# Filler matmuls on the tensor engine to hold its clock up through the waits of the attention and feed-forward phases

A Trainium2 kernel in raw Bass, reviewed for correctness before it was run.

## The reference

~~~python
import numpy as np
import jax
import jax.numpy as jnp
def _softmax(x, axis=-1):
    return jax.nn.softmax(x, axis=axis)
def _gelu(x):
    return jax.nn.gelu(x, approximate=True)
def _silu(x):
    return jax.nn.silu(x)
def _sigmoid(x):
    return jax.nn.sigmoid(x)
def _layernorm(x, axis=-1, eps=1e-05):
    m = jnp.mean(x, axis=axis, keepdims=True)
    v = jnp.var(x, axis=axis, keepdims=True)
    return (x - m) / jnp.sqrt(v + eps)
def _scatter_add(tgt, idx, src, axis=0):
    return tgt.at[idx].add(src)
def _segment_sum(src, seg, n):
    return jax.ops.segment_sum(src, seg, n)
kernel_name = 'mk_sandwich_d1_jaxref_r4_7f2b18'
def setup_inputs(seed: int=0):
    np.random.seed(seed)
    _w = jnp.asarray
    def _L0_attn_setup():
        import jax, jax.numpy as jnp
        import numpy as np
        B, N, DIM = (4, 1024, 256)
        H, M = (16, 64)
        HD = DIM // H
        def iterative_inv(mat, n_iter=6):
            m = mat.shape[-1]
            I = jnp.eye(m, dtype=mat.dtype)
            K = mat
            denom = jnp.max(jnp.sum(K, axis=-2), axis=-1)[:, :, None, None]
            V = jnp.swapaxes(K, -1, -2) / denom
            for _ in range(n_iter):
                KV = jnp.matmul(K, V)
                V = jnp.matmul(0.25 * V, 13 * I - jnp.matmul(KV, 15 * I - jnp.matmul(KV, 7 * I - KV)))
            return V
        def _reference_tuple_inner(x, w_qkv, w_proj):
            b, n, c = x.shape
            qkv = (x @ w_qkv).reshape(b, n, 3, H, HD)
            qkv = jnp.transpose(qkv, (2, 0, 3, 1, 4))
            Q, K, V = (qkv[0], qkv[1], qkv[2])
            Q = Q / jnp.asarray(HD ** 0.5, dtype=Q.dtype)
            Q_l = Q.reshape(b, H, M, n // M, HD).mean(axis=-2)
            K_l = K.reshape(b, H, M, n // M, HD).mean(axis=-2)
            kernel1 = jax.nn.softmax(jnp.einsum('bhnd,bhmd->bhnm', Q, K_l), axis=-1)
            kernel2 = jax.nn.softmax(jnp.einsum('bhmd,bhkd->bhmk', Q_l, K_l), axis=-1)
            kernel3 = jax.nn.softmax(jnp.einsum('bhmd,bhnd->bhmn', Q_l, K), axis=-1)
            SV = jnp.matmul(jnp.matmul(kernel1, iterative_inv(kernel2)), jnp.matmul(kernel3, V))
            SV = jnp.transpose(SV, (0, 2, 1, 3)).reshape(b, n, c)
            out = SV @ w_proj
            return (out, SV)
        key = jax.random.key(seed)
        k1, k2, k3 = jax.random.split(key, 3)
        x = jax.random.normal(k1, (B, N, DIM), dtype=jnp.float32)
        w_qkv = jax.random.normal(k2, (DIM, 3 * DIM), dtype=jnp.float32) * 0.02
        w_proj = jax.random.normal(k3, (DIM, DIM), dtype=jnp.float32) * 0.02
        return {'x': x, 'w_qkv': w_qkv, 'w_proj': w_proj}
    _L0_attn_in = _L0_attn_setup()
    def _L0_ffn_setup():
        import jax, jax.numpy as jnp
        import numpy as np
        E = 8
        D = 256
        DO = 256
        R = 64
        H = 64
        B, T = (8, 512)
        key = jax.random.key(seed)
        ks = jax.random.split(key, 12)
        s = lambda k, shape, fan: jax.random.normal(k, shape, jnp.float32) / np.sqrt(fan)
        return {'x': jax.random.normal(ks[0], (B, T, D), jnp.float32), 'W_base': s(ks[1], (D, DO), D), 'b_base': jnp.zeros((DO,), jnp.float32), 'Wd1': s(ks[2], (E, D, H), D), 'bd1': jnp.zeros((E, H), jnp.float32), 'Wd2': s(ks[3], (E, H, D), H), 'bd2': jnp.zeros((E, D), jnp.float32), 'Wa_down': s(ks[4], (E, D, R), D), 'ba_down': jnp.zeros((E, R), jnp.float32), 'Wa_up': s(ks[5], (E, R, DO), R), 'ba_up': jnp.zeros((E, DO), jnp.float32)}
    _L0_ffn_in = _L0_ffn_setup()
    _d = {'L0_attn_x': _L0_attn_in['x'], 'L0_attn_w_qkv': _L0_attn_in['w_qkv'], 'L0_attn_w_proj': _L0_attn_in['w_proj'], 'L0_ffn_W_base': _L0_ffn_in['W_base'], 'L0_ffn_b_base': _L0_ffn_in['b_base'], 'L0_ffn_Wd1': _L0_ffn_in['Wd1'], 'L0_ffn_bd1': _L0_ffn_in['bd1'], 'L0_ffn_Wd2': _L0_ffn_in['Wd2'], 'L0_ffn_bd2': _L0_ffn_in['bd2'], 'L0_ffn_Wa_down': _L0_ffn_in['Wa_down'], 'L0_ffn_ba_down': _L0_ffn_in['ba_down'], 'L0_ffn_Wa_up': _L0_ffn_in['Wa_up'], 'L0_ffn_ba_up': _L0_ffn_in['ba_up']}
    _x0 = _d['L0_attn_x']
    _d['L0_attn_x'] = jax.random.normal(jax.random.fold_in(jax.random.key(seed), 1), (16, 1024, 256), dtype=_x0.dtype)
    del _x0
    return _d
def reference(L0_attn_x, L0_attn_w_qkv, L0_attn_w_proj, L0_ffn_W_base, L0_ffn_b_base, L0_ffn_Wd1, L0_ffn_bd1, L0_ffn_Wd2, L0_ffn_bd2, L0_ffn_Wa_down, L0_ffn_ba_down, L0_ffn_Wa_up, L0_ffn_ba_up):
    def _L0_attn_ref(x, w_qkv, w_proj):
        import jax, jax.numpy as jnp
        import numpy as np
        B, N, DIM = (4, 1024, 256)
        H, M = (16, 64)
        HD = DIM // H
        def iterative_inv(mat, n_iter=6):
            m = mat.shape[-1]
            I = jnp.eye(m, dtype=mat.dtype)
            K = mat
            denom = jnp.max(jnp.sum(K, axis=-2), axis=-1)[:, :, None, None]
            V = jnp.swapaxes(K, -1, -2) / denom
            for _ in range(n_iter):
                KV = jnp.matmul(K, V)
                V = jnp.matmul(0.25 * V, 13 * I - jnp.matmul(KV, 15 * I - jnp.matmul(KV, 7 * I - KV)))
            return V
        def _reference_tuple_inner(x, w_qkv, w_proj):
            b, n, c = x.shape
            qkv = (x @ w_qkv).reshape(b, n, 3, H, HD)
            qkv = jnp.transpose(qkv, (2, 0, 3, 1, 4))
            Q, K, V = (qkv[0], qkv[1], qkv[2])
            Q = Q / jnp.asarray(HD ** 0.5, dtype=Q.dtype)
            Q_l = Q.reshape(b, H, M, n // M, HD).mean(axis=-2)
            K_l = K.reshape(b, H, M, n // M, HD).mean(axis=-2)
            kernel1 = jax.nn.softmax(jnp.einsum('bhnd,bhmd->bhnm', Q, K_l), axis=-1)
            kernel2 = jax.nn.softmax(jnp.einsum('bhmd,bhkd->bhmk', Q_l, K_l), axis=-1)
            kernel3 = jax.nn.softmax(jnp.einsum('bhmd,bhnd->bhmn', Q_l, K), axis=-1)
            SV = jnp.matmul(jnp.matmul(kernel1, iterative_inv(kernel2)), jnp.matmul(kernel3, V))
            SV = jnp.transpose(SV, (0, 2, 1, 3)).reshape(b, n, c)
            out = SV @ w_proj
            return (out, SV)
        return _reference_tuple_inner(x, w_qkv, w_proj)[0]
    def _L0_ffn_ref(x, W_base, b_base, Wd1, bd1, Wd2, bd2, Wa_down, ba_down, Wa_up, ba_up):
        import jax, jax.numpy as jnp
        import numpy as np
        E = 8
        D = 256
        DO = 256
        R = 64
        H = 64
        B, T = (8, 512)
        base = jnp.einsum('btd,do->bto', x, W_base) + b_base
        h = jax.nn.relu(jnp.einsum('btd,edh->ebth', x, Wd1) + bd1[:, None, None, :])
        recon = jnp.einsum('ebth,ehd->ebtd', h, Wd2) + bd2[:, None, None, :]
        losses = jnp.mean((recon - x[None]) ** 2, axis=(2, 3))
        idx = jnp.argmin(losses, axis=0)
        a = jax.nn.relu(jnp.einsum('btd,bdr->btr', x, Wa_down[idx]) + ba_down[idx][:, None, :])
        adapter_out = jnp.einsum('btr,bro->bto', a, Wa_up[idx]) + ba_up[idx][:, None, :]
        return base + adapter_out
    x = L0_attn_x
    x = x + _layernorm(_L0_attn_ref(_layernorm(x, axis=-1), L0_attn_w_qkv, L0_attn_w_proj), axis=-1)
    x = x + _layernorm(_L0_ffn_ref(_layernorm(x, axis=-1), L0_ffn_W_base, L0_ffn_b_base, L0_ffn_Wd1, L0_ffn_bd1, L0_ffn_Wd2, L0_ffn_bd2, L0_ffn_Wa_down, L0_ffn_ba_down, L0_ffn_Wa_up, L0_ffn_ba_up), axis=-1)
    return x
_drawn_inputs = setup_inputs
def setup_inputs(seed=0):
    import zlib
    import numpy as np
    out = dict(_drawn_inputs(seed))
    spreads = {'L0_ffn_b_base': (0.0, 0.1),
     'L0_ffn_bd1': (0.0, 0.1),
     'L0_ffn_bd2': (0.0, 0.1),
     'L0_ffn_ba_down': (0.0, 0.1),
     'L0_ffn_ba_up': (0.0, 0.1)}
    factors = {}
    for name, (base, spread) in spreads.items():
        noise = np.random.default_rng([zlib.crc32(name.encode()), seed]).standard_normal(out[name].shape)
        drawn = base * np.exp(spread * noise) if base else spread * noise
        out[name] = jnp.asarray(drawn.astype(out[name].dtype))
    for name, factor in factors.items():
        out[name] = (out[name] * factor).astype(out[name].dtype)
    return out
~~~

## The kernel before

This version passed the check below.

Parts that the change does not touch are left out, as marked.

~~~python
from contextlib import ExitStack
import concourse.bass as bass
from concourse import mybir
F32 = mybir.dt.float32
F16 = mybir.dt.float16
U32 = mybir.dt.uint32
ALU = mybir.AluOpType
ACT = mybir.ActivationFunctionType
AX = mybir.AxisListType
class Signal:
    def __init__(self, sem, per_batch, unit=1):
        self.sem, self.per_batch, self.unit = sem, per_batch, unit
    def at(self, batch, events):
        return (batch * self.per_batch + events) * self.unit
def first(batch):
    return isinstance(batch, int) and batch == 0
def sandwich_kernel(nc, x, w_qkv, w_proj, W_base, b_base, Wd1, bd1, Wd2, bd2, Wa_down, ba_down, Wa_up, ba_up, out):
    B, N, C = x.shape
    P = 128
    T = N // P
    KC = C // P
    HEADS, M = 16, 64
    D = C // HEADS
    PAIRS = HEADS // 2
    GROUP = N // M
    NE, _, HID = Wd1.shape
    EP = NE // 2
    EH = NE * HID
    HALF = N // 2
    EPS = 1e-5
    TINY = 1e-15
    FOLD = 128.0
    XA = M + D
    HD2 = 2 * D
    GP = P // HD2
    GR = P + C + P
    ESLOTS = 8
    SHIFT = 1.0
    ctx = ExitStack()
    with ctx:
        def sb(name, shape, dt=F32):
            return ctx.enter_context(nc.sbuf_tensor(name, shape, dt))
        def sig(name, per_batch, unit=1):
            return Signal(ctx.enter_context(nc.semaphore(name)), per_batch, unit)
# ... lines 45 to 87 left out
        QS = sb("QS", [P, PAIRS, N], F16)
        KS = sb("KS", [P, PAIRS, N], F16)
# ... lines 90 to 93 left out
        LB = sb("LB", [P, 2, 2, 2, P], F16)
        LC = sb("LC", [P, 2, 2, M], F16)
        V = sb("V", [P, T, PAIRS, HD2])
        E = sb("E", [P, ESLOTS, HALF])
# ... lines 98 to 109 left out
        X = sb("X", [P, PAIRS, XA])
# ... lines 111 to 116 left out
        Z = sb("Z", [P, 3, PAIRS, D])
# ... lines 118 to 121 left out
        H = sb("H", [P, 2, T, EH], F16)
# ... lines 123 to 134 left out
        ringA = [ctx.enter_context(nc.psum_tensor(f"ringA{i}", [P, 512], F32)) for i in range(3)]
        ringF = [ctx.enter_context(nc.psum_tensor(f"ringF{i}", [P, 512], F32)) for i in range(2)]
        NS = [ctx.enter_context(nc.psum_tensor(f"NS{i}", [P, 512], F32)) for i in range(2)]
        KV = ctx.enter_context(nc.psum_tensor("KV", [P, 512], F32))
        USES_A = ([("pk", k) for k in range(4)] + [("kl", 0), ("ql", 0)] + [("pv", k) for k in range(2)]
# ... lines 140 to 147 left out
        AHEAD = ("pl",)
        USES_F = ([("xs", 0)] + [("h", k) for k in range(T)] + [("gr", k) for k in range(EP)] + [("ls", 0)]
# ... lines 150 to 187 left out
        s_apart = ctx.enter_context(nc.semaphore("apart"))
# ... lines 189 to 270 left out
        N_LOADS = 1 + KC * 2 + 1 + 1 + 6
        block = ctx.enter_context(nc.Block())
        POOL_FOLD = 3
        POOL_EARLY = 16
        POOL_ATTN = 21
        POOL_CONSTS = 34
        POOL_DONE = POOL_CONSTS + 14
        DVE_QKV_MAX = 2
        DVE_QKV_ROWS = 4
        DVE_QKV = 12
        DVE_FFN_SUMS = 14
        DVE_FFN_MAX = 15
        DVE_FFN_ROWS = 17
        DVE_FFN_SCALES = 22
# ... lines 285 to 288 left out
        def _(sp):
# ... lines 290 to 304 left out
            def first_transposes():
                for g in range(2):
                    sp.wait_ge(xlo.sem, xlo.at(0, g + 1))
                    sp.dma_start_transpose(xT[:, 4 * g:4 * g + 4, :, :, :].rearrange("p t a k n -> p (t a k) n"),
                                           xin16[:, 4 * g:4 * g + 4, :].rearrange("p t c -> p (t c)")).then_inc(xt_in.sem, 16)
            sp.wait_ge(s_setp.sem, POOL_ATTN)
            sp.dma_start(KlB[96:128, :, :], KlB[0:4 * PAIRS, :, :]).then_inc(s_const.sem, 16)
# ... lines 312 to 326 left out
            def transposes(b):
# ... lines 328 to 332 left out
                for g in range(2):
                    sp.wait_ge(xlo.sem, xlo.at(b, g + 1))
                    sp.sem_inc(s_apart, 1)
                    sp.dma_start_transpose(xT[:, 4 * g:4 * g + 4, :, :, :].rearrange("p t a k n -> p (t a k) n"),
                                           xin16[:, 4 * g:4 * g + 4, :].rearrange("p t c -> p (t c)")).then_inc(xt_in.sem, 16)
            def transposes2(b):
                if b > 0:
# ... lines 340 to 351 left out
            def body(b, more):
                if more:
                    sp.wait_ge(full["pl"].sem, full["pl"].at(b, 1))
                    sp.sem_inc(s_apart, 1)
                    sp.wait_ge(xt_in.sem, xt_in.at(b, 2))
                    sp.sem_inc(s_apart, 1)
                    sp.dma_start(xin[:, :, :], tok(x[b + 1, :, :])).then_inc(x_in.sem, 16)
                for j in range(4):
# ... lines 360 to 367 left out
                    S = KS if j < 2 else QS
# ... lines 369 to 391 left out
        def _(pool):
# ... lines 393 to 468 left out
            G = T // 2
# ... lines 470 to 493 left out
            def norm2(b):
# ... lines 495 to 500 left out
                for g in range(2):
                    pool.wait_ge(x2hi.sem, x2hi.at(b, g + 1))
                    pool.sem_inc(s_apart, 1)
                    pool.tensor_tensor(x16[:, g * G:(g + 1) * G, 1, :], yout[:, g * G:(g + 1) * G, :],
# ... lines 505 to 514 left out
            def body(b, more):
                if not first(b):
                    norm2(b - 1)
                if more:
                    norm1(b + 1)
                if first(b):
                    ffn_weights()
                else:
# ... lines 523 to 534 left out
        def _(act):
            A = nc.scalar.activation
# ... lines 537 to 580 left out
            def kernel2_transposed(b):
                for q in range(2):
                    act.wait_ge(k2t_full.sem, k2t_full.at(b, q + 1))
                    A(K2Tc[:, 4 * q:4 * q + 4, :], NS[1 - q][:, 0:4 * M].rearrange("p (a m) -> p a m", a=4), ACT.Copy)\
                        .then_inc(k2t_blk.sem, 1)
            def fold_rows3(b):
# ... lines 587 to 601 left out
            def ns_copy(b, k):
                for q in range(2):
                    act.wait_ge(ns_b.sem, ns_b.at(b, 2 * k + q + 1))
                    A(T1[:, 4 * q:4 * q + 4, :], NS[q][:, 0:4 * XA].rearrange("p (a n) -> p a n", a=4), ACT.Copy)\
                        .then_inc(ns_t.sem, 1)
            def attn_out(b, ks):
# ... lines 608 to 610 left out
            def halves2(b, groups):
                if not first(b):
                    act.wait_ge(full["gr"].sem, full["gr"].at(b - 1, EP))
                for g in groups:
                    act.wait_ge(xn2.sem, xn2.at(b, 4 * g + 4))
                    A(x16[:, 4 * g:4 * g + 4, 0, :], yout[:, 4 * g:4 * g + 4, :], ACT.Copy).then_inc(x2hi.sem, 1)
            def sums2(b):
                A(xsum[:, :], take(b, "xs", 0)[:, 0:KC], ACT.Copy).then_inc(freed["xs"].sem, 1)
# ... lines 619 to 648 left out
            def body(b, more):
                ffn = not first(b)
                staged(b, (0, 1))
                landmarks(b)
# ... lines 653 to 676 left out
                for k in range(5):
                    ns_copy(b, k)
                    if ffn and k == 4:
                        adapter(b - 1)
                    if first(b) and k == 0:
                        act.wait_ge(s_setpe.sem, 1)
                        for c in range(KC):
# ... lines 684 to 692 left out
                if ffn:
                    for k in range(4):
                        ffn_out(b - 1, k)
                if first(b):
                    ffn_reduction()
                for k in range(ESLOTS, 2 * ESLOTS):
# ... lines 699 to 718 left out
        def _(pe):
            MM = nc.tensor.matmul
            TR = nc.tensor.transpose
# ... lines 722 to 747 left out
                    for q in range(EP):
                        for k in range(KC):
                            MM(ringF[0][:, q * P:(q + 1) * P], f_w2T[:, k, q, :], f_w2T[:, k, q, :], start=k == 0, stop=k == KC - 1)
                    for q in range(EP):
                        for k in range(KC):
                            MM(ringF[1][:, q * NE:(q + 1) * NE], f_w2T[:, k, q, :], b2T[:, k, :], start=k == 0, stop=k == KC - 1)
                    pe.wait_ge(s_set.sem, DVE_FFN_MAX)
                    TR(ringF[1][0:4, P:2 * P], amax[:, 0:4], identf[:, :])
                    for k in range(KC):
                        ins = MM(ringF[1][0:1, 64:64 + NE], onesf[:, 0:1], b2s[:, k, :], start=k == 0, stop=k == KC - 1)
                    ins.then_inc(s_setpe.sem, 1)
                elif part == 3:
                    pe.wait_ge(s_set.sem, DVE_FFN_ROWS)
                    MM(ringF[1][:, 80:84], mxb, identf[0:4, 0:4], start=True, stop=True).then_inc(s_setpe.sem, 1)
            pe.wait_ge(s_set.sem, DVE_QKV_MAX)
            TR(ringF[0][0:4, 0:P], amax[:, 0:4], identf[:, :]).then_inc(s_qkvpe.sem, 1)
            pe.wait_ge(s_set.sem, DVE_QKV_ROWS)
            MM(ringF[1][:, 80:84], mxb, identf[0:4, 0:4], start=True, stop=True).then_inc(s_qkvpe.sem, 1)
            PASSES = ((0, 0), (1, 0), (0, 1))
            def three(dst, left, right):
                n = 0
                for k in range(KC):
                    for a, c in PASSES:
                        ins = MM(dst, left(a, k), right(c, k), start=n == 0, stop=n == 3 * KC - 1)
                        n += 1
                return ins
            def done(ins, kind):
                ins.then_inc(full[kind].sem, 1)
            def get(b, kind, k):
                reader, batch, events = last_reader(b, kind, k)
                if not (isinstance(batch, int) and batch < 0):
                    pe.wait_ge(reader.sem, reader.at(batch, events))
                return bank(kind, k)
            def pool_tokens(b):
                pe.wait_ge(xhi.sem, xhi.at(b, 2))
                pe.wait_ge(xlo.sem, xlo.at(b, 2))
                ps = get(b, "pl", 0)
                for k in range(KC):
                    for t in range(T):
                        for h in range(2):
                            ins = MM(ps[:, k * M + 8 * t:k * M + 8 * t + 8],
                                     xin16[:, t, h * C + k * P:h * C + (k + 1) * P], pool16[:, :],
                                     start=h == 0, stop=h == 1)
                done(ins, "pl")
            def landmark_stacks(b):
                pe.wait_ge(freed["kl"].sem, freed["kl"].at(b, 1))
                for k in range(2):
                    ps = get(b, "lk", k)
                    for i in range(2):
                        q = 2 * k + i
                        for a, part in enumerate((0, 0, 1)):
                            ins = MM(ps[32 * a:32 * a + 32, i * 2 * P:(i + 1) * 2 * P], ident[:, 32 * q:32 * q + 32],
                                     LB[:, 0, part, :, :].rearrange("p g n -> p (g n)"), start=True, stop=True)
                    done(ins, "lk")
                ps = get(b, "lk", 2)
                for q in range(4):
                    for a, part in enumerate((0, 1, 0)):
                        ins = MM(ps[32 * a:32 * a + 32, q * P:(q + 1) * P], ident[:, 32 * q:32 * q + 32],
                                 LC[:, part, :, :].rearrange("p g m -> p (g m)"), start=True, stop=True)
                done(ins, "lk")
                pe.wait_ge(freed["ql"].sem, freed["ql"].at(b, 1))
                for k in range(2):
                    ps = get(b, "lq", k)
                    for i in range(2):
                        q = 2 * k + i
                        for a, part in enumerate((0, 0, 1)):
                            ins = MM(ps[32 * a:32 * a + 32, i * 2 * P:(i + 1) * 2 * P], ident[:, 32 * q:32 * q + 32],
                                     LB[:, 1, part, :, :].rearrange("p g n -> p (g n)"), start=True, stop=True)
                    done(ins, "lq")
            def tokens(b, ks):
                for k in ks:
                    j, h = k // 2, k % 2
                    c0 = (C if j < 2 else 0) + (j % 2) * P
                    ps = get(b, "pk", k)
                    if k == 0 and first(b):
                        pe.wait_ge(freed["pl"].sem, freed["pl"].at(0, 1))
                    done(three(ps[:, :], lambda a, kc: wqkv[:, a, kc, c0:c0 + P],
                               lambda a, kc: xT[:, 4 * h:4 * h + 4, a, kc, :]), "pk")
            def values(b, ks):
                for k in ks:
                    ps = get(b, "pv", k)
                    for i in range(2):
                        t = 2 * k + i
                        ins = three(ps[:, i * C:(i + 1) * C], lambda a, kc: xT[:, t, a, kc, :],
                                    lambda a, kc: wqkv[:, a, kc, 2 * C:3 * C])
                    done(ins, "pv")
            def project(b):
                pe.wait_ge(xt_in.sem, xt_in.at(b, 2))
                tokens(b, range(4))
                pe.wait_ge(freed["pl"].sem, freed["pl"].at(b, 1))
                for kind, c0 in (("kl", C), ("ql", 0)):
                    ps = get(b, kind, 0)
                    for g in range(2):
                        ins = three(ps[:, g * M:(g + 1) * M], lambda a, kc: wqkv[:, a, kc, c0 + g * P:c0 + (g + 1) * P],
                                    lambda a, kc: xlT[:, a, kc, :])
                    done(ins, kind)
                values(b, (0, 1))
                landmark_stacks(b)
            def kernel2_scores(b):
                pe.wait_ge(freed["lk"].sem, freed["lk"].at(b, 3))
                pe.wait_ge(freed["lq"].sem, freed["lq"].at(b, 2))
                if not first(b):
                    pe.wait_ge(th_done.sem, th_done.at(b - 1, 3))
                for p in range(PAIRS):
                    ins = MM(NS[0][:, p * M:(p + 1) * M], QlB[0:96, p, :], KlC[0:96, p, :], start=True, stop=True)
                ins.then_inc(s2_full.sem, 1)
            def halves(dst, left, right, p):
                for e in range(2):
                    r = slice(e * M, (e + 1) * M)
                    ins = MM(dst[r, :], left[r, p, :], right(r, e, p), start=True, stop=True)
                return ins
            def kernel2_transpose(b):
                pe.wait_ge(k2.sem, k2.at(b, 5))
                if not first(b):
                    pe.wait_ge(th_done.sem, th_done.at(b - 1, 4))
                for q in range(2):
                    for i in range(4):
                        ins = halves(NS[1 - q][:, i * M:(i + 1) * M], K2c,
                                     lambda r, e, p: identf[r, e * M:(e + 1) * M], 4 * q + i)
                    ins.then_inc(k2t_full.sem, 1)
            def denominator_rows(b):
                pe.wait_ge(dm.sem, dm.at(b, 1))
                TR(NS[1][0:PAIRS, 0:P], st2[:, 3, :], identf[:, :]).then_inc(ct_full.sem, 1)
            def first_iterate(b):
                pe.wait_ge(dm.sem, dm.at(b, 3))
                MM(NS[1][:, 256:256 + PAIRS], Wt[0:PAIRS, 0, :], identf[0:PAIRS, 0:PAIRS],
                   start=True, stop=True).then_inc(cb_full.sem, 1)
                pe.wait_ge(k2t_blk.sem, k2t_blk.at(b, 2))
                for p in range(PAIRS):
                    ins = halves(NS[0][:, p * M:(p + 1) * M], K2Tc, lambda r, e, p: K2Tc[r, p, :], p)
                ins.then_inc(a0_full.sem, 1)
            def maxima3(b, k):
# ... lines 880 to 895 left out
            def fold3_transpose(b):
                pe.wait_ge(m3_step.sem, m3_step.at(b, 4))
                done(TR(get(b, "f3", 0)[0:2 * PAIRS, :].bitcast(F16)[:, 0:P], F3[:, :, :].rearrange("p a j -> p (a j)"),
                        ident[:, :]), "f3")
            def fold1_transpose(b):
                pe.wait_ge(m1_step.sem, m1_step.at(b, 3))
                ps = get(b, "f1", 0)[0:4 * PAIRS, :].bitcast(F16)
                for t in range(T):
                    ins = TR(ps[:, t * P:(t + 1) * P], F1[:, t, :, :].rearrange("p a j -> p (a j)"), ident[:, :])
                done(ins, "f1")
            def scores3(b, k):
# ... lines 907 to 915 left out
            def sum_values(b, k):
                g, t = k // T, k % T
                pe.wait_ge(freed["s3"].sem, freed["s3"].at(b, k + 1))
                if k == 0:
                    pe.wait_ge(freed["pv"].sem, freed["pv"].at(b, 4))
                    if not first(b):
                        pe.wait_ge(w_done.sem, w_done.at(b - 1, 3))
                for i in range(2):
# ... lines 924 to 940 left out
            def ns_first(b, k):
# ... lines 942 to 945 left out
                for q in range(2):
                    if k:
                        pe.wait_ge(ns_x.sem, ns_x.at(b, 2 * k - 1 + q))
                    for p in range(4 * q, 4 * q + 4):
                        ins = halves(NS[q][:, (p % 4) * XA:(p % 4 + 1) * XA], X[:, :, 0:M], lambda r, e, p: X[r, p, :], p)
                    ins.then_inc(ns_full.sem, 1)
            def ns_second(b, k):
                for q in range(2):
                    pe.wait_ge(ns_t.sem, ns_t.at(b, 2 * k + q + 1))
                    for p in range(4 * q, 4 * q + 4):
                        ins = halves(NS[q][:, (p % 4) * XA:(p % 4 + 1) * XA], Bc, lambda r, e, p: T1[r, p, :], p)
                    ins.then_inc(ns_full.sem, 1)
            def thin(b, i, with_ffn):
# ... lines 959 to 963 left out
                for p in range(PAIRS):
                    ins = halves(NS[i % 2][:, p * D:(p + 1) * D], left,
                                 lambda r, e, p: X[r, p, M:XA] if i == 0 else Z[r, i - 1, p, :], p)
                ins.then_inc(th_full.sem, 1)
# ... lines 968 to 973 left out
            def sum_exponentials(b, i):
                pe.wait_ge(freed["s1"].sem, freed["s1"].at(b, GP * (i + 1)))
                if i == 2:
                    pe.wait_ge(freed["ss"].sem, freed["ss"].at(b, 1))
                if i == 3:
                    pe.wait_ge(freed["sv"].sem, freed["sv"].at(b, 2))
                done(tiled(bank("ss", i), lambda j: sel32[:, :], i), "ss")
            def attend(b, i):
                if i == 0:
# ... lines 983 to 985 left out
                if i == 3:
                    pe.wait_ge(freed["ss"].sem, freed["ss"].at(b, 3))
                done(tiled(bank("sv", i), lambda j: Yblk[:, (i % 2) * GP + j, :], i), "sv")
            def output_projection(b, ks):
# ... lines 990 to 999 left out
            def channel_sums(b):
                pe.wait_ge(x2hi.sem, x2hi.at(b, 2))
                pe.wait_ge(x2lo.sem, x2lo.at(b, 2))
                ps = get(b, "xs", 0)
# ... lines 1004 to 1011 left out
            def hidden(b, t):
                if first(b) and t == 0:
                    pe.wait_ge(s_setp.sem, POOL_DONE)
                if t % 4 == 0:
# ... lines 1016 to 1023 left out
            def gram(b, q, tiles):
# ... lines 1025 to 1028 left out
                for t in tiles:
                    first, last = t == 0, t == T - 1
                    for i, (a, dst, src) in enumerate((
                            (0, ps[:, 0:P], H[:, 0, t, own]),
                            (0, ps[:, P:P + C], x16[:, t, 0, :]), (0, ps[:, P:P + C], x16[:, t, 1, :]),
                            (1, ps[:, P + C:GR], H[:, 0, t, own]), (1, ps[:, P:P + C], x16[:, t, 0, :]))):
                        ins = MM(dst, H[:, a, t, own], src, start=first and i == 0, stop=last and i >= 3, skip_group_check=True)
                if T - 1 in tiles:
                    done(ins, "gr")
# ... lines 1038 to 1044 left out
                done(ins, "ls")
            def adapter(b):
                pe.wait_ge(sel.sem, sel.at(b, 3))
                for k in range(2):
                    ps = get(b, "dn", k)
                    done(three(ps[0:HID, :], lambda a, kc: dsel[:, a, kc, :],
                               lambda a, kc: x2T[:, 4 * k:4 * k + 4, a, kc, :]), "dn")
            def ffn_bank(b, k):
                if k:
                    get(b, "ff", k)
                else:
                    pe.wait_ge(freed["dn"].sem, freed["dn"].at(b, 2))
            def ffn_part(b, k, i, part):
                t = 2 * k + i
                reg = bank("ff", k)[:, i * C:(i + 1) * C]
                for n in range(2 * part, 2 * part + 2):
                    kc, (a, c) = n // 3, PASSES[n % 3]
                    if n < 3 * KC:
                        MM(reg, x2T[:, t, a, kc, :], wbase[:, c, kc, :], start=n == 0, stop=False)
                    elif n == 3 * KC:
                        ins = MM(reg, hid[:, t * P:(t + 1) * P], usel[:, :], start=False, stop=True)
                        if i == 1:
                            done(ins, "ff")
            def ffn(b, k):
                ffn_bank(b, k)
                for i in range(2):
                    for part in range(4):
                        ffn_part(b, k, i, part)
            def body(b, more):
                ffn_too = not first(b)
                project(b)
                tokens(b, (4, 5))
                kernel2_scores(b)
                for k in range(16):
                    maxima3(b, k)
                    if k in (3, 7):
                        values(b, (k // 4 + 2,))
                    if k in (7, 9):
                        tokens(b, (k // 2 + 3,))
                if ffn_too:
                    channel_sums(b - 1)
                    hidden(b - 1, 0)
                fold3_transpose(b)
                if ffn_too:
                    for t in (1, 2, 3):
                        hidden(b - 1, t)
                for k in range(16):
                    maxima1(b, k)
                    scores3(b, k)
                    if k >= 2:
                        sum_values(b, k - 2)
                    if k == 6:
                        kernel2_transpose(b)
                    if ffn_too and k in (1, 3, 5, 7):
                        hidden(b - 1, 4 + k // 2)
                    if k == 10:
                        denominator_rows(b)
                    if k == 12:
                        first_iterate(b)
                for k in range(14, 16):
                    sum_values(b, k)
                if ffn_too:
                    gram(b - 1, 0, range(0, T // 2))
                values_transpose(b)
                fold1_transpose(b)
                if ffn_too:
                    gram(b - 1, 0, range(T // 2, T))
                for k in range(5):
                    ns_first(b, k)
                    if first(b):
                        ffn_weights(k)
                    if ffn_too and k < 3:
                        gram(b - 1, k + 1, range(0, T // 2))
                    elif ffn_too and k == 3:
                        losses(b - 1)
                    elif ffn_too:
                        adapter(b - 1)
# ... lines 1122 to 1129 left out
                    if ffn_too and k < 3:
                        gram(b - 1, k + 1, range(T // 2, T))
                    if ffn_too and k == 4:
                        ffn(b - 1, 0)
                for i in range(4):
                    thin(b, i, ffn_too and i > 0)
                    if i == 0:
                        sum_exponentials(b, 1)
                attend(b, 0)
                for k in range(8, 11):
                    scores1(b, k)
                attend(b, 1)
                for k in range(11, 14):
                    scores1(b, k)
                sum_exponentials(b, 2)
                for k in range(14, 16):
                    scores1(b, k)
                attend(b, 2)
                sum_exponentials(b, 3)
                output_projection(b, (0, 1))
                attend(b, 3)
                if more:
                    pool_tokens(b + 1)
                output_projection(b, (2, 3))
            pe.wait_ge(s_set.sem, 1)
            pool_tokens(0)
            pe.wait_ge(s_set.sem, DVE_QKV)
            pe.wait_ge(s_const.sem, 32)
            body(0, True)
            body(1, True)
            for b in range(2, B - 1):
                body(b, True)
            body(B - 1, False)
            channel_sums(B - 1)
            for t in range(T):
                hidden(B - 1, t)
            for q in range(EP):
                gram(B - 1, q, range(T))
            losses(B - 1)
            adapter(B - 1)
            for k in range(4):
                ffn(B - 1, k)
        @block.vector
        def _(dve):
            V_ = nc.vector
            made = [0]
            def step(ins):
                made[0] += 1
                ins.then_inc(s_set.sem, 1)
                dve.wait_ge(s_set.sem, made[0])
            def both(ins_list):
                step(ins_list[-1])
            def token_statistics(b, i, src, ready, per, tiles):
                for t in tiles:
                    if t % per == 0:
                        dve.wait_ge(ready.sem, ready.at(b, t // per + 1))
                    V_.bn_stats(stats[:, i, t, :], src[:, t, :]).then_inc(st_done[i].sem, 1)
            def aggregate(b, i):
                dve.wait_ge(st_done[i].sem, st_done[i].at(b, T))
                dve.sem_inc(s_apart, 1)
                for t in range(T):
                    V_.bn_aggr(mv[:, i, t, :], stats[:, i, t, :]).then_inc(st_done[i].sem, 1)
            amx = lambda dst, src, ax: V_.tensor_reduce(dst, src, ax, ALU.max, apply_absolute_value=True)
            def split(src, col, hi, lo):
                step(V_.tensor_scalar(src, src, inv_w[:, col:col + 1], None, ALU.mult))
                step(V_.tensor_copy(hi, src))
                step(V_.tensor_tensor(lo, src, hi, ALU.subtract))
            def maximum_rows(ps):
                step(V_.reduce_max(mxr, ps, AX.X))
                step(V_.tensor_copy(mxb, mxr.to_broadcast([4, P])))
            def scales(cols):
                step(V_.tensor_scalar(scale_w[:, cols], ringF[1][:, 80 + cols.start:80 + cols.stop], TINY, None, ALU.max))
                step(V_.tensor_scalar(scale_w[:, cols].bitcast(U32), scale_w[:, cols].bitcast(U32), 0x7F800000, None, ALU.bitwise_and))
                step(V_.reciprocal(inv_w[:, cols], scale_w[:, cols]))
            dve.wait_ge(s_setp.sem, POOL_EARLY)
            V_.reduce_sum(head_mask[:, :], hm4.rearrange("p q j -> p j q"), AX.X)
            step(V_.tensor_copy(ident[:, :], identf[:, :]))
            token_statistics(0, 0, xin, x_in, T, range(T))
            aggregate(0, 0)
# ... lines 1209 to 1218 left out
            step(V_.tensor_scalar(score_scale[:, :], score_scale[:, :], D ** -0.5, None, ALU.mult))
            split(f_qkv, 0, wqkv[:, 0, :, :], wqkv[:, 1, :, :])
            assert made[0] == DVE_QKV, made[0]
            dve.wait_ge(s_load.sem, 16 * N_LOADS)
# ... lines 1223 to 1271 left out
            def staged(b, ks):
                for k in ks:
                    j, h = k // 2, k % 2
                    dve.wait_ge(pk_hi.sem, pk_hi.at(b, k + 1))
                    cols = slice(h * HALF, (h + 1) * HALF)
                    V_.tensor_tensor(stage[:, j % 2, 1, cols], bank("pk", k)[:, :], stage[:, j % 2, 0, cols],
                                     ALU.subtract).then_inc(freed["pk"].sem, 1)
            def landmarks(b):
                for n, kind in enumerate(("kl", "ql")):
# ... lines 1281 to 1284 left out
                    for h in range(2):
                        cols = slice(h * M, (h + 1) * M)
                        ins = V_.scalar_tensor_tensor(out=LB[:, n, 1, :, cols], in0=ps, scalar=head_mask[:, h:h + 1],
                                                      in1=LB[:, n, 0, :, cols], op0=ALU.mult, op1=ALU.subtract)
                    ins.then_inc(freed[kind].sem, 1)
            bcast = lambda v, n: v.unsqueeze(2).to_broadcast([v.shape[0], PAIRS, n])
            def kernel2_softmax(b):
                dve.wait_ge(s2_full.sem, s2_full.at(b, 1))
                s2 = NS[0][:, :].rearrange("p (a m) -> p a m", a=PAIRS)
                V_.reduce_max(st2[:, 0, :], s2, AX.X).then_inc(k2.sem, 1)
                dve.wait_ge(k2.sem, k2.at(b, 1))
# ... lines 1296 to 1306 left out
            def denominator_maxima(b):
                dve.wait_ge(ct_full.sem, ct_full.at(b, 1))
                V_.reduce_max(dmax[:, :], NS[1][0:PAIRS, 0:P].rearrange("p (a m) -> p a m", a=2), AX.X).then_inc(dm.sem, 1)
                dve.wait_ge(dm.sem, dm.at(b, 2))
                V_.tensor_copy(dmaxb, dmax[:, :].unsqueeze(2).to_broadcast([PAIRS, 2, M])).then_inc(dm.sem, 1)
            def first_iterate(b):
                dve.wait_ge(cb_full.sem, cb_full.at(b, 1))
                V_.reciprocal(cinv[:, :], NS[1][:, 256:256 + PAIRS]).then_inc(dm.sem, 1)
                dve.wait_ge(dm.sem, dm.at(b, 4))
                dve.wait_ge(a0_full.sem, a0_full.at(b, 1))
                V_.tensor_tensor(X[:, :, 0:M], NS[0][:, :].rearrange("p (a m) -> p a m", a=PAIRS), bcast(cinv[:, :], M),
                                 ALU.mult).then_inc(a0_done.sem, 1)
            def maxima3(b, k):
# ... lines 1320 to 1333 left out
            def fold1_rows(b):
# ... lines 1335 to 1339 left out
                F = flat(F1[:, :, :, :])
# ... lines 1341 to 1365 left out
            def ns_b_blocks(b, k):
                dve.wait_ge(ns_g.sem, ns_g.at(b, k + 1))
                for q in range(2):
                    dve.wait_ge(ns_full.sem, ns_full.at(b, 4 * k + q + 1))
                    ps = NS[q][:, 0:4 * XA].rearrange("p (a n) -> p a n", a=4)
                    V_.scalar_tensor_tensor(out=Bc[:, 4 * q:4 * q + 4, :], in0=ps[:, :, 0:M], scalar=-0.25,
                                            in1=G7[:, 4 * q:4 * q + 4, :], op0=ALU.mult, op1=ALU.add).then_inc(ns_b.sem, 1)
            def ns_update(b, k):
                for q in range(2):
                    dve.wait_ge(ns_full.sem, ns_full.at(b, 4 * k + q + 3))
                    ps = NS[q][:, 0:4 * XA].rearrange("p (a n) -> p a n", a=4)
                    V_.scalar_tensor_tensor(out=X[:, 4 * q:4 * q + 4, :], in0=X[:, 4 * q:4 * q + 4, :], scalar=3.25,
                                            in1=ps, op0=ALU.mult, op1=ALU.add).then_inc(ns_x.sem, 1)
            def thin(b, i):
                dve.wait_ge(th_full.sem, th_full.at(b, i + 1))
                ps = NS[i % 2][:, 0:PAIRS * D].rearrange("p (a d) -> p a d", a=PAIRS)
                if i < 2:
                    V_.scalar_tensor_tensor(out=Z[:, i, :, :], in0=X[:, :, M:XA], scalar=(7.0, 15.0)[i], in1=ps,
# ... lines 1384 to 1392 left out
            def invert_sums(b, i, part):
                cols = slice((i // 2) * HALF + part * HALF // 2, (i // 2) * HALF + (part + 1) * HALF // 2)
                if part == 0:
                    dve.wait_ge(full["ss"].sem, full["ss"].at(b, i + 1))
                ins = V_.reciprocal(svT[:, i % 2, cols], bank("ss", i)[:, part * HALF // 2:(part + 1) * HALF // 2])
                if part:
                    ins.then_inc(freed["ss"].sem, 1)
            def attended(b, i):
                half = svT[:, i % 2, (i // 2) * HALF:(i // 2 + 1) * HALF]
                dve.wait_ge(freed["ss"].sem, freed["ss"].at(b, i + 1))
                V_.tensor_tensor(half, half, take(b, "sv", i)[:, :], ALU.mult).then_inc(freed["sv"].sem, 1)
            def hidden(b, t):
# ... lines 1405 to 1416 left out
            def gram(b, q):
                if q == 0:
                    if not first(b):
                        dve.wait_ge(freed["gr"].sem, freed["gr"].at(b - 1, EP))
                else:
                    dve.wait_ge(freed["gr"].sem, freed["gr"].at(b, q))
                if first(b) and q == 0:
                    dve.wait_ge(s_red.sem, 3)
                V_.tensor_tensor_reduce(out=take(b, "gr", q)[:, 0:GR], in0=bank("gr", q)[:, 0:GR], in1=R2[:, q, :], scale=1.0, scalar=0.0,
# ... lines 1426 to 1432 left out
            def route(b):
# ... lines 1434 to 1442 left out
                dve.sem_inc(s_apart, 1)
                if first(b):
                    dve.wait_ge(s_setp.sem, POOL_DONE)
                expert = V_.value_load(idx8[0:1, 0:1], min_val=0, max_val=NE - 1)
# ... lines 1447 to 1550 left out
_INS = ['L0_attn_x', 'L0_attn_w_qkv', 'L0_attn_w_proj', 'L0_ffn_W_base', 'L0_ffn_b_base', 'L0_ffn_Wd1', 'L0_ffn_bd1',
        'L0_ffn_Wd2', 'L0_ffn_bd2', 'L0_ffn_Wa_down', 'L0_ffn_ba_down', 'L0_ffn_Wa_up', 'L0_ffn_ba_up']
_OUTS = [((16, 1024, 256), 'float32')]
def kernel(**inputs):
# ... lines 1555 to 1560 left out
    for name in _INS:
        a = _np.ascontiguousarray(inputs[name])
        arrays[f"in_{name}_dram"] = a
        args.append(nc.dram_tensor(f"in_{name}_dram", a.shape, _mybir.dt.from_np(a.dtype), kind="ExternalInput").ap())
    for i, (shape, dtype) in enumerate(_OUTS):
        dt = _mybir.dt.from_np(_np.dtype(dtype))
        args.append(nc.dram_tensor(f"out_{i}_dram", shape, dt, kind="ExternalOutput").ap())
# ... lines 1568 to 1572 left out
~~~

## The change

The tensor engine's clock falls when the engine idles, so the change adds `keep_warm`, which multiplies `ident` by the first columns of `wqkv` into the spare bank `NS[1]`; nothing reads the result. The calls stand where the engine otherwise waits: before the first projection, between the `maxima3` steps, around `fold3_transpose` in the first batch, and around `channel_sums` in the tail. Waits on `freed["ss"]` keep the filler off `NS[1]` until the previous batch's sums are read. Waits on `xt_in` and `x2hi` place the first and last bursts just before the real work.

~~~diff
--- before.py
+++ after.py
@@ -777,8 +777,11 @@
                 reader, batch, events = last_reader(b, kind, k)
                 if not (isinstance(batch, int) and batch < 0):
                     pe.wait_ge(reader.sem, reader.at(batch, events))
                 return bank(kind, k)
+            def keep_warm(cols, times=1):
+                for _ in range(times):
+                    MM(NS[1][:, 0:cols], ident[:, :], wqkv[:, 0, 0, 0:cols], start=True, stop=True)
             def pool_tokens(b):
                 pe.wait_ge(xhi.sem, xhi.at(b, 2))
                 pe.wait_ge(xlo.sem, xlo.at(b, 2))
                 ps = get(b, "pl", 0)
@@ -831,8 +834,11 @@
                         ins = three(ps[:, i * C:(i + 1) * C], lambda a, kc: xT[:, t, a, kc, :],
                                     lambda a, kc: wqkv[:, a, kc, 2 * C:3 * C])
                     done(ins, "pv")
             def project(b):
+                if first(b):
+                    pe.wait_ge(xt_in.sem, xt_in.at(0, 1))
+                    keep_warm(512, 8)
                 pe.wait_ge(xt_in.sem, xt_in.at(b, 2))
                 tokens(b, range(4))
                 pe.wait_ge(freed["pl"].sem, freed["pl"].at(b, 1))
                 for kind, c0 in (("kl", C), ("ql", 0)):
@@ -1074,18 +1080,27 @@
                 ffn_too = not first(b)
                 project(b)
                 tokens(b, (4, 5))
                 kernel2_scores(b)
+                if not first(b):
+                    pe.wait_ge(freed["ss"].sem, freed["ss"].at(b - 1, 4))
                 for k in range(16):
+                    if k not in (0, 4, 8, 10):
+                        keep_warm(512)
                     maxima3(b, k)
                     if k in (3, 7):
                         values(b, (k // 4 + 2,))
                     if k in (7, 9):
+                        keep_warm(512, 2)
                         tokens(b, (k // 2 + 3,))
                 if ffn_too:
                     channel_sums(b - 1)
                     hidden(b - 1, 0)
+                if first(b):
+                    keep_warm(512, 6)
                 fold3_transpose(b)
+                if first(b):
+                    keep_warm(512, 6)
                 if ffn_too:
                     for t in (1, 2, 3):
                         hidden(b - 1, t)
                 for k in range(16):
@@ -1159,9 +1174,13 @@
             body(1, True)
             for b in range(2, B - 1):
                 body(b, True)
             body(B - 1, False)
+            pe.wait_ge(freed["ss"].sem, freed["ss"].at(B - 1, 4))
+            pe.wait_ge(x2hi.sem, x2hi.at(B - 1, 1))
+            keep_warm(512, 12)
             channel_sums(B - 1)
+            keep_warm(512, 12)
             for t in range(T):
                 hidden(B - 1, t)
             for q in range(EP):
                 gram(B - 1, q, range(T))
~~~

## The check

The check is the build for the chip, then a run in the instruction-level simulator with its race detector on. The run must end, and the outputs must be finite and agree with the reference within bounds. The ways it can end:

A. it passes
B. a data race: two accesses to the same memory (SBUF, PSUM or DRAM) that nothing orders, a PSUM bank conflict among them
C. a semaphore race: a wait that different increments can meet, or an increment or clear that is not ordered with a wait and can change what the wait sees
D. deadlock or hang: instructions wait on each other for ever, whether the build finds the cycle, the simulator stops, or the run times out
E. NaN or inf turns up in an output or on the way
F. wrong values: finite, but they differ from the reference by more than the check allows
G. a read of memory that was never written or still holds another tile's data, or an access out of bounds
H. the build refuses the kernel: no space, an operand or instruction that the hardware rules do not allow, or a check of the builder such as low-precision accumulation
I. the chip stops the program with an error

## The review, before the run

**Bank `NS[1]`, readers of the previous batch.** The filler overwrites all 512 columns.
- The visible uses are `kernel2_transpose`, `denominator_rows`, `first_iterate`, the `ns_*` steps and odd `thin` steps. The `bank` table is not shown.
- `sum_exponentials(b, 3)` waits for `freed["sv"].at(b, 2)`, so `ss` 3 reuses the bank of `sv` 1, plausibly `NS[1]`.
- The added `freed["ss"].at(b - 1, 4)` covers its last read, because `invert_sums` increments on its second half.
- `output_projection(b - 1, (2, 3))` needs `attended(b - 1, 3)`, so earlier `sv` reads should also be over.
- The tail repeats the wait with `B - 1`. Safe.

**Bank `NS[1]`, same batch.** From `kernel2_scores` to `kernel2_transpose` (k == 6 of the later loop), the visible code touches only `NS[0]` of the pair. The filler before batch 0's projection meets no visible earlier use of `NS[1]`. Later writers are on the same engine and open with `start=True`. Every filler matmul is a complete group and writes only `NS[1]`, a bank apart from `KV` and the rings, so no accumulation in `KV` or the rings is disturbed.

**Operands.** `ident` is written before `DVE_QKV`. `split` fills `wqkv[:, 0, :, :]`, and the PE passes `pe.wait_ge(s_set.sem, DVE_QKV)` before `body(0, True)`. A row holds 3C = 768 columns, so 0:512 is in bounds. The output is 512 fp32, exactly one bank. The dtypes match those of existing matmuls. `project` has no local `first`, so its `first(b)` is the module function.

**Progress.** `freed["ss"]` event 4 of batch b-1 must already occur for that batch's attention output. `x2hi.at(B - 1, 1)` is weaker than the wait for 2 in `channel_sums`, and one ACT stream raises it in order. No new cycle appears.

**Numerics.** Nothing reads the filler's product, so values cannot change.

**`xt_in`, the least trusted place.** `project` now begins, in batch 0, with `pe.wait_ge(xt_in.sem, xt_in.at(0, 1))`.
- `xt_in` counts two DMA transposes per batch at 16 each, so this waits for 16 out of 32.
- `first_transposes` issues both on SP. It waits only for `xlo.at(0, g + 1)` before each; it does not wait for transpose 0 before issuing transpose 1.
- `pool_tokens(0)` has already made the PE wait for `xlo.at(0, 2)`, so both transposes may be in flight when the PE reaches the new wait.
- The count 16 can therefore come from transpose 0, from transpose 1, or from part of each.

The Trainium skill's page "DMA: Bandwidth & Descriptors" says completion on one issuing engine is not FIFO, and that two in-flight DMAs sharing a semaphore can meet a wait meant for the first.

The old visible waits on `xt_in`, one on SP and one on PE, both use `at(b, 2)`, where only the full total passes. That holds although `tokens(b, ...)` with h = 0 needs only the first transpose. The new wait is the first visible one at an intermediate count.

The data are not at risk: the filler does not read `xT`, and the full wait follows before `tokens`. A detector that checks the semaphore itself would still object, because which increment releases the wait is undetermined.

The counter-argument lies in unseen code. `hidden` has an `if t % 4 == 0:` that probably waits per transposed group of `x2T`. If that uses one shared semaphore with unordered DMAs, the detector tolerates the pattern and this version passes. Separate semaphores, or a wait between the two transposes, would leave the objection standing.

Chances: A 37%, B 6%, C 50%, D 2%, E 1%, F 1%, G 1%, H 1%, I 1%.
Forecast: C

## The result

The version failed with a semaphore race.

~~~text
SemaphoreRace: PE (I-6822) waits for semaphore $171 x_transposed >= 16, which can be met by SP (I-72) (incremented it to 16) and also by SP (I-74) (incremented it to 32): on hardware the wait may pass after either.
~~~

## The repair

A later version passed the same check. Against the failing version:

~~~diff
--- before.py
+++ after.py
@@ -830,20 +830,19 @@
                 for k in ks:
                     ps = get(b, "pv", k)
                     for i in range(2):
                         t = 2 * k + i
                         ins = three(ps[:, i * C:(i + 1) * C], lambda a, kc: xT[:, t, a, kc, :],
                                     lambda a, kc: wqkv[:, a, kc, 2 * C:3 * C])
                     done(ins, "pv")
             def project(b):
                 if first(b):
-                    pe.wait_ge(xt_in.sem, xt_in.at(0, 1))
-                    keep_warm(512, 8)
+                    keep_warm(512, 10)
                 pe.wait_ge(xt_in.sem, xt_in.at(b, 2))
                 tokens(b, range(4))
                 pe.wait_ge(freed["pl"].sem, freed["pl"].at(b, 1))
                 for kind, c0 in (("kl", C), ("ql", 0)):
                     ps = get(b, kind, 0)
                     for g in range(2):
                         ins = three(ps[:, g * M:(g + 1) * M], lambda a, kc: wqkv[:, a, kc, c0 + g * P:c0 + (g + 1) * P],
                                     lambda a, kc: xlT[:, a, kc, :])
                     done(ins, kind)
~~~

## Why

The fault is one new line at the head of `project`, inside `if first(b):`, namely `pe.wait_ge(xt_in.sem, xt_in.at(0, 1))`.

**The arithmetic.** `Signal.at` returns `(batch * self.per_batch + events) * self.unit`. With batch 0 and one event that is one unit, whatever `per_batch` is. The declaration of `xt_in` is among the lines left out. The transposes raise it with `.then_inc(xt_in.sem, 16)`, and the message shows a threshold of 16, so the unit is 16. The name `x_transposed` is matched to `xt_in` by this threshold, by the two SP increments and by the line that the repair removes.

**The increments.** `first_transposes` issues a `dma_start_transpose` for each `g` in `range(2)`, both on SP and both adding 16 to the same semaphore. Inside that loop each is preceded only by `sp.wait_ge(xlo.sem, xlo.at(0, g + 1))`. That orders a transpose after the data it reads. It does not order the second transpose after the first one's completion, nor after the PE's wait.

**How the message comes about.** Two increments of 16 are outstanding towards a wait for 16. In the simulator SP (I-72) took the count to 16 and SP (I-74) took it to 32. Nothing shown makes the second hold back until PE (I-6822) has passed. The checker therefore reports that the wait "can be met by" either: "on hardware the wait may pass after either". The Trainium skill's page "DMA: Bandwidth & Descriptors" gives the hardware ground: DMA completion is not first-in-first-out per issuing engine, and completions of two DMAs that share a semaphore can fill each other's count.

The next wait, `pe.wait_ge(xt_in.sem, xt_in.at(b, 2))`, needs 32 in batch 0. Neither increment alone can satisfy it, so it has one meaning: both transposes are complete. That line stood in the version that passed before the change.

**The repair.** Deleting the intermediate wait removes the fault. It is a cure rather than a way to quiet the checker, because the wait protected no data. `keep_warm` reads `ident` and `wqkv` and writes `NS[1]`. It does not read `xT`. The operands are ordered by `pe.wait_ge(s_set.sem, DVE_QKV)` ahead of `body(0, True)`. The true consumer, `tokens(b, range(4))`, still stands behind the wait for 32. What is lost is only the placing of the filler: it no longer waits for progress of the transposes.

Going from `keep_warm(512, 8)` to `keep_warm(512, 10)` has nothing to do with the race. It adds two filler matmuls to the burst.

The other additions remain in the version that passed: the filler elsewhere and the waits on `freed["ss"]`. So does `pe.wait_ge(x2hi.sem, x2hi.at(B - 1, 1))`, also a partial count. Its visible increments, in `halves2`, are on ACT compute instructions of one in-order engine, so which increment reaches the count first is fixed.

**Not settled.** No run tries a semaphore per transpose, or an SP wait between the two transposes; either should tie the wait to the first transpose alone (not run). No timing is shown, so whether the filler still bridges the idle stretch as well is unknown.

## On a chip

Here only the checker objects, as far as the code shows: a wait that passes on the wrong completions merely starts the filler sooner or later, the filler never reads `xT`, and `tokens` still waits for 32. The ambiguity itself is real on hardware by the Trainium skill's page "DMA: Bandwidth & Descriptors", and it could give stale data if work behind the wait read the first transposed half. No chip run is shown.

## The review in hindsight

The review forecast the right letter and named the right line. The deciding step was to count the semaphore and then ask which DMA could supply the count: "it does not wait for transpose 0 before issuing transpose 1", hence "The count 16 can therefore come from transpose 0, from transpose 1, or from part of each."

It was strengthened by a comparison with the older code: both visible waits on `xt_in` used `at(b, 2)`, even where half would have been enough for the h = 0 tokens. It also kept two questions apart: the data were not at risk, yet the wait itself could be undetermined. Harmless filler did not lead it to conclude that the wait was harmless to the checker.

The 37% left on passing rested on a guess about left-out lines of `hidden`. The review marked it as unseen and said what would leave the objection standing, so this is a fair reserve rather than a flaw.

## What to carry to other kernels

When a change adds a wait on a semaphore raised by DMAs, list every DMA that may be in flight at that moment and check that only one set of completions can reach the threshold. Two DMAs issued in order on one queue need not complete in order, so a partial count on a shared semaphore does not say which has landed. Apply this to waits that only place work in time and guard no data: the checker judges the wait, not the use made of it. If such a wait seems to guard nothing, removing it is one remedy, after checking that no access behind it, reuse of a bank included, relied on it.
